# A change to a kernel

A Trainium2 kernel in Tile. Each change is traced through the code before it is run; then its result is given, and at the end why.

## The kernel

This version passes the check below. Parts that the changes do not touch are left out, as marked.

~~~python
from contextlib import ExitStack
import numpy as np
import concourse.bass as bass
import concourse.tile as tile
from concourse import mybir
from concourse._compat import with_exitstack
F32 = mybir.dt.float32
I32 = mybir.dt.int32
AF = mybir.ActivationFunctionType
ALU = mybir.AluOpType
# ... lines 11 to 17 stand in the diff
W = 256
HEADS = 4
DH = 32
NREL = 23
SCALE = DH ** -0.5
NEG = -1.0e30
NPAIR = 16
XC = 131
XW = 272
DEN_LOW, DEN_HIGH = 1.0e-24, 1.0e36
def host_constants():
    ident = np.eye(P, dtype=np.float32)
    gavg = np.zeros((P, P), np.float32)
    for g in range(P // 4):
        gavg[4 * g : 4 * g + 4, 4 * g : 4 * g + 4] = 0.25
    kb = np.zeros((HEADS, 32, 6, 10), np.float32)
    for c in range(10):
        kb[:, c, :, c] = 1.0
    for r in range(6):
        kb[:, 10 + r, r, :] = 1.0
    kb[:, 16, :, 6:] = NEG
    kb[:, 17, :, :4] = NEG
    flag = np.zeros((2, 4 * NPAIR * 4, 2, 4), np.float32)
    flag[0, :, 0] = 1.0
    flag[1, :, 1] = 1.0
    hot = np.zeros((HEADS, 32, 64), np.float32)
    for key in range(64):
        j, i = divmod(key, 6)
        if key < 60:
            if j < 6:
                hot[:, j, key] = 1.0
# ... lines 49 to 61 left out
    return {
# ... lines 63 to 66 left out
        "c_flag": flag.reshape(2, 4 * NPAIR, 32),
# ... lines 68 to 70 left out
class Norms:
# ... lines 72 to 75 left out
    def chunk(self, st, n, t):
        for c in range(t.shape[1] // 2):
            self.nc.vector.bn_stats(
                st[:, n + c, :], t[:, 2 * c : 2 * c + 2, :].rearrange("p a w -> p (a w)")
            )
    def group(self, st, ps_pool, name):
# ... lines 82 to 84 left out
        pm = ps_pool.tile([P, 512], F32, tag="pj", name=f"pm_{name}")
# ... lines 86 to 93 left out
        pv = ps_pool.tile([P, 512], F32, tag="pj", name=f"pv_{name}")
        nc.tensor.matmul(pv[:, 0:1], gavg, q, start=True, stop=True)
        v = small.tile([P, 1], F32, tag="v", name=f"v_{name}")
        nc.vector.tensor_scalar(v, pv[:, 0:1], 1e-5, None, ALU.add)
# ... lines 98 to 107 left out
def attention_fast(tc, io, x1_d, norm, st_x, st_y, tags, ends):
    nc = tc.nc
    x = io["x"]
    NB, _, H, _ = x.shape
    NS = H // 8
    NU = 2 * NB * NS
    with ExitStack() as l0:
        cst = l0.enter_context(tc.tile_pool(name="f_cst", bufs=1))
        ps_pj = l0.enter_context(tc.tile_pool(name="f_pj", bufs=4, space=PSUM))
        ps_s = l0.enter_context(tc.tile_pool(name="f_s", bufs=1, space=PSUM))
# ... lines 118 to 129 left out
        xn = [cst.tile([P, 2, 2, XC, 6], F32, tag=f"f_xn{i}", name=f"f_xn{i}") for i in range(2)]
        kt = [
# ... lines 132 to 134 left out
        vt = cst.tile([P, NPAIR, HEADS, 2, 33], F32, tag="f_vt", name="f_vt")
        sc = [ps_s.tile([P, 512], F32, tag=f"s{h}", name=f"f_s{h}") for h in range(HEADS)]
        xq = cst.tile([P, 4, 4, 4, 2 * NPAIR], F32, tag="f_xq", name="f_xq")
        wb = cst.tile([P, 4, 4, HEADS, 32], F32, tag="f_wb", name="f_wb")
        for i in range(2):
            nc.gpsimd.memset(xn[i], 0.0)
            for r in range(2):
                nc.gpsimd.memset(kt[r][i], 0.0)
        nc.gpsimd.memset(vt, 0.0)
        for c in range(2):
            nc.gpsimd.memset(vt[64 * c : 64 * c + 64, :, :, c, 32:33], 1.0)
        nc.gpsimd.memset(wb, 0.0)
        with ExitStack() as setup:
            sp = setup.enter_context(tc.tile_pool(name="f_setup", bufs=6))
            wq_nat = sp.tile([P, P], F32, tag="wq_nat", name="f_wq_nat", bufs=1)
            nc.sync.dma_start(wq_nat, io["w_q"])
            relT = sp.tile([P, 2 * NREL], F32, tag="relT", name="f_relT", bufs=1)
            nc.sync.dma_start(relT, io["relT"])
            g_rel = sp.tile([P, HEADS, 2 * NREL], F32, tag="g_rel", name="f_g_rel", bufs=1)
            for h in range(HEADS):
                pg = ps_pj.tile([P, 512], F32, tag="pj", name=f"f_pg_{h}")
                nc.tensor.matmul(
                    pg[:, : 2 * NREL], wq_nat[32 * h : 32 * h + 32, :],
                    relT[32 * h : 32 * h + 32, :], start=True, stop=True,
                )
                nc.scalar.mul(g_rel[:, h, :], pg[:, : 2 * NREL], SCALE)
            for t in range(4):
                o = 11 - 2 * t
                nc.scalar.copy(wb[:, t, 0, :, 0:6], g_rel[:, :, o : o + 11 : 2])
                nc.scalar.copy(wb[:, t, 0, :, 6:12], g_rel[:, :, o : o + 11 : 2])
                for t1 in range(1, 4):
                    nc.scalar.copy(wb[:, t, t1, :, 0:12], wb[:, t, 0, :, 0:12])
                o = NREL + 11 - 2 * t
                for t2 in range(4):
                    nc.scalar.copy(wb[:, t2, t, :, 12:18], g_rel[:, :, o : o + 11 : 2])
            for s in range(NS):
                t = sp.tile([P, 8, W], F32, tag="sx", name=f"f_sx_0_{s}")
                nc.sync.dma_start(t, x[0, :, 8 * s : 8 * s + 8, :])
                norm.chunk(st_x[0], 4 * s, t)
# ... lines 174 to 180 stand in the diff
            norm.chunk(st_x[b], 2 * c, t)
        def load_rows(k):
            b, s = divmod(k, NS)
            t = rawp.tile([P, 10, W], F32, tag="raw", name=f"f_raw_{k}")
            n = min(10, H - 8 * s)
            nc.sync.dma_start(t[:, 0:n, :], x[b, :, 8 * s : 8 * s + n, :])
            raws[k] = t
        def normalise(k):
            b, s = divmod(k, NS)
            if s == 0:
                norms[b] = norm.group(st_x[b], ps_pj, f"x{b}")
                st_y[b] = norm.new(f"st_y{b}", tags[(2 * b + 2) % 3])
                if b + 1 < NB:
                    st_x[b + 1] = norm.new(f"st_x{b + 1}", tags[(2 * b + 1) % 3])
            mean, rstd = norms[b]
            cur, prev = xn[k % 2], xn[(k + 1) % 2]
            cells = cur.rearrange("p r c j i -> p (r c) j i")
            if s == 0:
                nc.gpsimd.memset(cells[:, :, :, 0:1], 0.0)
                lo = 0
            else:
                nc.gpsimd.tensor_copy(
                    cells[:, :, :, 0:2], prev.rearrange("p r c j i -> p (r c) j i")[:, :, :, 4:6]
                )
                lo = 1
            hi = min(10, H - 8 * s) // 2
            rows = raws[k].rearrange("p (i r) (j c) -> p c r j i", r=2, c=2)
            for c in range(2):
                nc.vector.tensor_scalar(
                    cur[:, :, c, 1:129, 1 + lo : 1 + hi], rows[:, c, :, :, lo:hi], mean, rstd,
                    ALU.subtract, ALU.mult,
# ... lines 212 to 224 stand in the diff
                nc.tensor.matmul(
                    pk[:, : n * P], wkT, xt[:, r, c, 1:129, lo:hi], start=True, stop=True
                )
# ... lines 228 to 235 stand in the diff
            k, r = divmod(u, 2)
            q = wk.tile([P, 2, 512], F32, tag="q", name=f"f_q_{u}")
            qs[u] = q
            def part(c):
                pq = ps_pj.tile([P, 512], F32, tag="pj", name=f"f_pq_{u}_{c}")
                nc.tensor.matmul(
                    pq, wq_s, xn[k % 2][:, r, c, 1:129, 1:5], start=True, stop=True
                )
                nc.scalar.copy(q[:, c, :], pq)
            return [lambda c=c: part(c) for c in range(2)]
        def coefficients(k, t2):
            if t2 == 0:
                cfs[k] = wk.tile([P, 4, NPAIR, 2, 4, 4], F32, tag="cf", name=f"f_cf_{k}")
            cf = cfs[k].rearrange("p a n e b t -> p e b t (a n)")
            bank = []
            def part(t1):
                if t1 == 0:
                    bank.append(ps_pj.tile([P, 512], F32, tag="pj", name=f"f_pa_{k}_{t2}"))
                pa = bank[0]
                nc.tensor.matmul(
                    pa[:, P * t1 : P * t1 + P], wb[:, t2, t1].rearrange("p h x -> p (h x)"),
                    xq[:, t2, t1].rearrange("p a m -> p (a m)"), start=True, stop=True,
                )
                if t1 == 3:
                    by_e = pa.rearrange("p (t m e) -> p e t m", t=4, e=2)
                    nc.scalar.activation(
                        cf[:, 0, t2], by_e[:, 0], AF.Identity, bias=keep[:, 1:2], scale=keep[:, 0:1]
                    )
                    nc.vector.tensor_scalar(
                        cf[:, 1, t2], by_e[:, 1], keep[:, 2:3], keep[:, 3:4], ALU.mult, ALU.add
                    )
            return [lambda t=t: part(t) for t in range(4)]
        def values(u, j):
            k, r = divmod(u, 2)
            xt = xn[k % 2].rearrange("p r c j i -> p r c (j i)")
            bank = []
            def part(n):
                if n == 0:
                    bank.append(ps_pj.tile([P, 512], F32, tag="pj", name=f"f_pv_{u}_{j}"))
                pv = bank[0]
                for c in range(2):
                    o = 48 * (4 * j + n)
                    nc.tensor.matmul(
                        pv[64 * c : 64 * c + 64, P * n : P * n + P], xt[:, r, c, o : o + 64], wvT,
# ... lines 280 to 284 left out
                        (nc.vector.tensor_copy if c else nc.scalar.copy)(
                            vt[rows, 4 * j : 4 * j + 4, :, c, 0:32],
                            pv[rows].rearrange("p (n h d) -> p n h d", n=4, h=HEADS),
                        )
            return [lambda n=n: part(n) for n in range(4)]
        def biases(u):
            k, r = divmod(u, 2)
            for h in range(HEADS):
                rows = slice(32 * h, 32 * h + 32)
                for c in range(2):
                    nc.tensor.matmul(
                        sc[h][64 * c : 64 * c + 64, :], hot[rows, :],
                        cfs[k].rearrange("p a n e b t -> p a (n e b t)")[rows, 2 * r + c],
                        start=True, stop=False, skip_group_check=True,
                    )
        def scores(u, half):
            k, r = divmod(u, 2)
            keys_k = kt[r][k % 2].rearrange("p c j i -> p c (j i)")
            for n in range(8 * half, 8 * half + 8):
                for h in range(HEADS):
                    rows = slice(32 * h, 32 * h + 32)
                    for c in range(2):
                        nc.tensor.matmul(
                            sc[h][64 * c : 64 * c + 64, 32 * n : 32 * n + 32],
                            keys_k[rows, c, 48 * n : 48 * n + 64], qs[u][rows, c, 32 * n : 32 * n + 32],
                            start=False, stop=n == NPAIR - 1, skip_group_check=True,
                        )
            if half:
                pts[u] = wk.tile([P, HEADS, 512], F32, tag="p", name=f"f_p_{u}", bufs=1)
                for h in range(HEADS):
# ... lines 315 to 321 stand in the diff
            for lo, hi in ((0, 6), (6, 11), (11, NPAIR)):
                bank = ps_pj.tile([P, 512], F32, tag="pj", name=f"f_o_{u}_{lo}")
                po = bank[:, 0 : 66 * (hi - lo)].rearrange("p (n c d) -> p n c d", c=2, d=33)
                for n in range(lo, hi):
                    for h in range(HEADS):
                        nc.tensor.matmul(
                            po[32 * h : 32 * h + 32, n - lo], p[:, h, 32 * n : 32 * n + 32],
                            vt[:, n, h], start=True, stop=True,
                        )
                rc = rcs[0][:, r, lo:hi]
                nc.vector.reciprocal(rc, po[:, :, :, 32:33])
                nc.vector.tensor_tensor(
# ... lines 334 to 339 stand in the diff
                ots[u, c] = ot
            if r == 1:
                flat = rcs[0].rearrange("p a b c d -> p (a b c d)")
                ok = wk.tile([P, 4 * NPAIR], F32, tag="ok", name=f"f_ok_{k}")
                nc.vector.tensor_scalar(ok, flat, 1.0 / DEN_HIGH, None, ALU.is_ge)
                nc.vector.scalar_tensor_tensor(ok, flat, 1.0 / DEN_LOW, ok, ALU.is_le, ALU.mult)
                nc.vector.tensor_reduce(ends[:, k : k + 1], ok, AX.X, ALU.min)
# ... lines 347 to 353 stand in the diff
                nc.vector.tensor_tensor(
# ... lines 355 to 371 stand in the diff
            for u in range(NU + 1):
                k, r = divmod(u, 2)
# ... lines 374 to 403 stand in the diff
    nc = tc.nc
    NB, _, H, _ = io["x"].shape
    NS = H // 8
    with ExitStack() as l1:
        cst = l1.enter_context(tc.tile_pool(name="f_l1c", bufs=1))
        rawp = l1.enter_context(tc.tile_pool(name="f_raw1", bufs=4))
# ... lines 410 to 418 stand in the diff
        nc.sync.dma_start(w3, io["w3"])
        w4 = cst.tile([P, 3, 32], F32, tag="w4", name="w4")
        nc.sync.dma_start(w4, io["w4g"])
        sel = cst.tile([P, P], F32, tag="sel", name="sel")
        nc.sync.dma_start(sel, io["c_sel"])
        w1s = cst.tile([P, 2, P], F32, tag="w1s", name="w1s")
        nc.vector.tensor_add(w1s[:, 0], w1[:, 4], w1[:, 3])
        nc.vector.tensor_add(w1s[:, 1], w1[:, 2], w1[:, 1])
        xn = [cst.tile([P, 12, 260], F32, tag=f"xm{i}", name=f"xm{i}") for i in range(2)]
        for i in range(2):
            nc.gpsimd.memset(xn[i], 0.0)
        raws = {}
        def load_rows1(b, s):
            if s == 0:
                pre = rawp.tile([P, 8, W], F32, tag="raw", name=f"raw1_{b}_pre")
                nc.sync.dma_start(pre[:, 5:8, :], x1_d[b][0][:, 0:3, :])
                raws[b, -1] = pre
            t = rawp.tile([P, 8, W], F32, tag="raw", name=f"raw1_{b}_{s}")
            nc.sync.dma_start(t[:, 0:5, :], x1_d[b][s][:, 3:8, :])
            if s + 1 < NS:
                nc.sync.dma_start(t[:, 5:8, :], x1_d[b][s + 1][:, 0:3, :])
            raws[b, s] = t
        def normalise1(b, s, k, mean, rstd):
            cur, prev = xn[k % 2], xn[(k + 1) % 2]
            if s == 0:
                nc.gpsimd.memset(cur[:, 0:1, :], 0.0)
                nc.vector.tensor_scalar(
                    cur[:, 1:4, 2 : 2 + W], raws[b, -1][:, 5:8, :], mean, rstd, ALU.subtract, ALU.mult
                )
# ... lines 448 to 454 stand in the diff
                nc.gpsimd.memset(cur[:, 4 + n : 12, :], 0.0)
        norms = {}
        t1s, sms, p1s = {}, {}, {}
        def start_strip(k):
            b, s = divmod(k, NS)
            if s == 0:
                norms[b] = norm.group(st_y[b], ps_pj, f"y{b}")
            load_rows1(b, s)
            normalise1(b, s, k, *norms[b])
        def row_sums(k):
            s = k % NS
            xt = xn[k % 2]
            sms[k] = sm = tp.tile([P, 6, W], F32, tag="sm", name=f"sm_{k}")
            lo = 0 if s == 0 else 2
            if s > 0:
                nc.scalar.copy(sm[:, 0:2], sms[k - 1][:, 4:6])
            nc.vector.tensor_tensor(
                sm[:, lo:6], xt[:, 2 * lo : 12 : 2, 2 : 2 + W], xt[:, 2 * lo + 1 : 12 : 2, 2 : 2 + W],
                ALU.add,
            )
# ... lines 475 to 481 stand in the diff
                        pg[32 * j : 32 * j + 32, :], w4[:, tap, :],
                        xt[:, 2 * j + 1 : 2 * j + 3, 2 * tap : 2 * tap + W],
                        start=tap == 0, stop=tap == 2,
                    )
            t4 = wk.tile([P, 512], F32, tag="t4", name=f"t4_{k}")
            nc.scalar.copy(t4, pg)
            t3 = wk.tile([P, 8, W], F32, tag="t3", name=f"t3_{k}")
            y = wk.tile([P, 8, W], F32, tag="y", name=f"y_{k}")
            ts[k] = t4, t3, y
        def taps(name, n, terms):
            pa = ps_a.tile([P, 512], F32, tag="a", name=f"a_{name}")
            for i, (w, rows) in enumerate(terms):
                nc.tensor.matmul(pa[:, : n * W], w, rows, start=i == 0, stop=i == len(terms) - 1)
            return pa[:, : n * W].rearrange("p (r w) -> p r w", w=W)
        def first_rows(k):
            s = k % NS
            xt = xn[k % 2]
            t1s[k] = t1 = tp.tile([P, 10, W], F32, tag="t1", name=f"t1_{k}")
            p1s[k] = p1 = tp.tile([P, 5, W], F32, tag="p1", name=f"p1_{k}")
            if s == 0:
                nc.gpsimd.memset(t1[:, 0:1, :], 0.0)
                top = taps(
                    f"{k}_first", 1,
                    [(w1[:, tap], xt[:, tap - 1 : tap, 2 : 2 + W]) for tap in (2, 3, 4)],
                )
                nc.scalar.copy(t1[:, 1:2, :], top)
                top = taps(
                    f"{k}_p1", 1,
                    [(w1[:, 3 - 2 * i], xt[:, 3 - 2 * i : 4 - 2 * i, 2 : 2 + W]) for i in range(2)],
                )
                nc.scalar.copy(p1[:, 0:1], top)
            else:
                nc.scalar.copy(t1[:, 0:2, :], t1s[k - 1][:, 8:10, :])
                nc.scalar.copy(p1[:, 0:1], p1s[k - 1][:, 4:5])
            if s + 1 == NS:
                nc.gpsimd.memset(t1[:, 9:10, :], 0.0)
        def vertical(k, m):
            s = k % NS
            xt, sm, t1, p1 = xn[k % 2], sms[k], t1s[k], p1s[k]
            def rows(j):
                return xt[:, j : j + 3 : 2, 2 : 2 + W]
            pa = taps(f"{k}_p1_{m}", 2, [(w1[:, 3 - 2 * i], rows(2 * m + 1 - 2 * i)) for i in range(2)])
            nc.scalar.copy(p1[:, m - 1 : m + 1], pa)
            pa = taps(f"{k}_p0_{m}", 2, [(w1[:, 4 - 2 * i], rows(2 * m - 2 * i)) for i in range(3)])
            nc.vector.tensor_tensor(t1[:, 2 * m - 2 : 2 * m + 1 : 2, :], pa, p1[:, m - 2 : m], ALU.add)
            both = wk.tile([P, 2, W], F32, tag="both", name=f"both_{k}_{m}")
            nc.vector.tensor_tensor(both, pa, p1[:, m - 1 : m + 1], ALU.add)
            pa = taps(
                f"{k}_p2_{m}", 2,
                [(w, sm[:, m - i : m - i + 2]) for i, w in enumerate((w1s[:, 0], w1s[:, 1], w1[:, 0]))],
            )
            n = 1 if m == 4 and s + 1 == NS else 2
            nc.vector.tensor_tensor(
                t1[:, 2 * m - 1 : 2 * m + 2 * n - 2 : 2, :], pa[:, 0:n], both[:, 0:n], ALU.subtract
            )
            t3 = ts[k][1]
            j = 2 * m - 4
            nc.scalar.activation(t3[:, j : j + 4], t1[:, j : j + 4, :], AF.Copy, scale=w3[:, 0:1])
            for tap in (1, 2):
                nc.vector.scalar_tensor_tensor(
# ... lines 542 to 592 stand in the diff
    NS = H // 8
    with ExitStack() as ctx:
        glob = ctx.enter_context(tc.tile_pool(name="f_glob", bufs=1))
        dram = ctx.enter_context(tc.tile_pool(name="f_dram", bufs=1, space=DRAM))
        small = ctx.enter_context(tc.tile_pool(name="f_small", bufs=4))
        gavg = glob.tile([P, P], F32, tag="f_gavg", name="f_gavg")
        nc.sync.dma_start(gavg, io["c_gavg"])
        x1_d = [
            [dram.tile([P, 8, W], F32, tag=f"f_x1_{b}_{s}", name=f"f_x1_{b}_{s}") for s in range(NS)]
            for b in range(NB)
        ]
        norm = Norms(nc, glob, small, gavg, NS)
        tags = ("f_st0", "f_st1", "f_st2")
        st_x, st_y = {0: norm.new("f_st_x0", tags[0])}, {}
        ends = glob.tile([P, NB * NS], F32, tag="f_ends", name="f_ends")
        attention_fast(tc, io, x1_d, norm, st_x, st_y, tags, ends)
        good = in_range(tc, glob, ends)
        convolutions_fast(tc, io, x1_d, norm, st_y, out)
        count = nc.values_load(good, min_val=0, max_val=P)
    with tc.If(count < P):
        tile_halo_attention_then_conv(tc, io, out)
def in_range(tc, glob, ends):
    nc = tc.nc
    with ExitStack() as ctx:
        sp = ctx.enter_context(tc.tile_pool(name="f_range", bufs=1))
        ps = ctx.enter_context(tc.tile_pool(name="f_range_ps", bufs=1, space=PSUM))
        both = sp.tile([P, 1], F32, tag="both", name="both")
        nc.vector.tensor_reduce(both, ends, AX.X, ALU.min)
        ones = sp.tile([P, 1], F32, tag="ones", name="ones")
        nc.vector.memset(ones, 1.0)
# ... lines 623 to 628 left out
def tile_halo_attention_then_conv(ctx: ExitStack, tc: tile.TileContext, io, out):
    nc = tc.nc
    x = io["x"]
    NB, _, H, _ = x.shape
    NS = H // 8
    glob = ctx.enter_context(tc.tile_pool(name="glob", bufs=1))
    dram = ctx.enter_context(tc.tile_pool(name="dram", bufs=1, space=DRAM))
    small = ctx.enter_context(tc.tile_pool(name="small", bufs=4))
# ... lines 637 to 642 left out
    x1_d = [
        [dram.tile([P, 8, W], F32, tag=f"x1_{b}_{s}", name=f"x1_{b}_{s}") for s in range(NS)]
        for b in range(NB)
# ... lines 646 to 651 left out
    def group_norm(st, ps_pool, name):
        mv = small.tile([P, 2], F32, tag="mv", name=f"mv_{name}")
        nc.vector.bn_aggr(mv, st.rearrange("p n k -> p (n k)"))
        pm = ps_pool.tile([P, 512], F32, tag="pj", name=f"pm_{name}")
# ... lines 656 to 663 left out
        pv = ps_pool.tile([P, 512], F32, tag="pj", name=f"pv_{name}")
        nc.tensor.matmul(pv[:, 0:1], gavg, q, start=True, stop=True)
        v = small.tile([P, 1], F32, tag="v", name=f"v_{name}")
        nc.vector.tensor_scalar(v, pv[:, 0:1], 1e-5, None, ALU.add)
# ... lines 668 to 677 left out
    st_x, st_y = {0: new_stats("st_x0", "st0")}, {}
    with ExitStack() as l0:
        cst = l0.enter_context(tc.tile_pool(name="l0c", bufs=1))
        ps_pj = l0.enter_context(tc.tile_pool(name="ps_pj", bufs=3, space=PSUM))
        ps_s = l0.enter_context(tc.tile_pool(name="ps_s", bufs=2, space=PSUM))
        ps_t = l0.enter_context(tc.tile_pool(name="ps_t", bufs=1, space=PSUM))
        ps_o = l0.enter_context(tc.tile_pool(name="ps_o", bufs=1, space=PSUM))
# ... lines 685 to 696 left out
        xn = [cst.tile([P, 12, XW], F32, tag=f"xn{i}", name=f"xn{i}") for i in range(2)]
        kt = [cst.tile([P, 4, 6, 130], F32, tag=f"kt{i}", name=f"kt{i}") for i in range(2)]
        qbd = [cst.tile([P, NPAIR, HEADS, 4, 8], F32, tag=f"qbd{i}", name=f"qbd{i}") for i in range(2)]
        abd = cst.tile([P, 4, NPAIR, HEADS, 4, 8], F32, tag="abd", name="abd")
        xu = [cst.tile([P, NPAIR, 6, 10], F32, tag=f"xu{i}", name=f"xu{i}") for i in range(2)]
        pt = [cst.tile([P, 8, 64], F32, tag=f"pt{i}", name=f"pt{i}") for i in range(3)]
        vt = [cst.tile([P, 4, HEADS, 33], F32, tag=f"vt{i}", name=f"vt{i}") for i in range(3)]
        for i in range(2):
            nc.gpsimd.memset(xn[i], 0.0)
            nc.gpsimd.memset(kt[i], 0.0)
# ... lines 707 to 715 left out
        setup = ctx.enter_context(ExitStack())
        sp = setup.enter_context(tc.tile_pool(name="setup", bufs=1))
# ... lines 718 to 722 left out
        for h in range(HEADS):
            pg = ps_pj.tile([P, 512], F32, tag="pj", name=f"pg_{h}")
            nc.tensor.matmul(
                pg[:, : 2 * NREL], wq_nat[32 * h : 32 * h + 32, :], relT[32 * h : 32 * h + 32, :],
                start=True, stop=True,
            )
            nc.scalar.mul(g_rel[:, h, :], pg[:, : 2 * NREL], SCALE)
        nc.gpsimd.memset(wb, 0.0)
        for t1 in range(4):
            for e in range(2):
                for t2 in range(4):
                    o = 11 - 2 * t2
                    nc.vector.tensor_copy(
                        wb[:, t1, 4 * e + t2, :, 4 * e : 4 * e + 6], g_rel[:, :, o : o + 11 : 2]
                    )
                    o = NREL + 11 - 2 * t1
                    nc.vector.tensor_copy(wb[:, t1, 4 * e + t2, :, 10:16], g_rel[:, :, o : o + 11 : 2])
# ... lines 740 to 744 left out
        rawp = l0.enter_context(tc.tile_pool(name="raw", bufs=3))
        x1p = l0.enter_context(tc.tile_pool(name="x1", bufs=3))
        wk = l0.enter_context(tc.tile_pool(name="wk", bufs=2))
        def stats_chunk(b, c):
            t = rawp.tile([P, 4, W], F32, tag="sx", name=f"sx_{b}_{c}", bufs=2)
            nc.sync.dma_start(t, x[b, :, 4 * c : 4 * c + 4, :])
            chunk_stats(st_x[b], 2 * c, t)
        raws = {}
        def load_rows(b, s):
            if s == 0:
                pre = rawp.tile([P, 2, W], F32, tag="pre", name=f"raw_{b}_pre", bufs=1)
                nc.sync.dma_start(pre, x[b, :, 0:2, :])
                raws[b, -1] = pre
            t = rawp.tile([P, 8, W], F32, tag="raw", name=f"raw_{b}_{s}")
            n = min(8, H - 8 * s - 2)
            nc.sync.dma_start(t[:, 0:n, :], x[b, :, 8 * s + 2 : 8 * s + 2 + n, :])
            raws[b, s] = t
        def normalise(b, s, k, mean, rstd):
            cur, prev = xn[k % 2], xn[(k + 1) % 2]
            if s == 0:
                nc.gpsimd.memset(cur[:, 0:2, :], 0.0)
                nc.vector.tensor_scalar(
                    cur[:, 2:4, 2 : 2 + W], raws[b, -1], mean, rstd, ALU.subtract, ALU.mult
                )
            else:
                nc.gpsimd.tensor_copy(cur[:, 0:4, 0:260], prev[:, 8:12, 0:260])
            n = min(8, H - 8 * s - 2)
            nc.vector.tensor_scalar(
                cur[:, 4 : 4 + n, 2 : 2 + W], raws[b, s][:, 0:n, :], mean, rstd, ALU.subtract, ALU.mult
            )
            if n < 8:
                nc.gpsimd.memset(cur[:, 4 + n : 12, :], 0.0)
        def keys(b, s, k):
            cur, prev = kt[k % 2], kt[(k + 1) % 2]
            xt = xn[k % 2]
            if s > 0:
                nc.gpsimd.tensor_copy(cur[:, :, 0:2, :], prev[:, :, 4:6, :])
            for ab in range(4):
                r, c = ab // 2, ab % 2
                for lo, hi in ((0, 2), (2, 6)) if s == 0 else ((2, 6),):
                    n = hi - lo
                    pk = ps_pj.tile([P, 512], F32, tag="pj", name=f"pk_{k}_{ab}_{lo}")
                    nc.tensor.matmul(
                        pk[:, : n * P], wkT, xt[:, 2 * lo + r : 2 * hi : 2, 2 + c : 2 + W : 2],
                        start=True, stop=True,
                    )
                    nc.scalar.copy(
                        cur[:, ab, lo:hi, 1:129], pk[:, : n * P].rearrange("p (r c) -> p r c", c=P)
                    )
        def unfold(k, ab):
            r, c = ab // 2, ab % 2
            xv = xn[k % 2].rearrange("p r (k c) -> p k r c", c=16)
            nc.gpsimd.tensor_copy(xu[ab % 2][:, :, :, 0:8], xv[:, 0:NPAIR, r : r + 11 : 2, c : c + 15 : 2])
            nc.gpsimd.tensor_copy(xu[ab % 2][:, :, :, 8:10], xv[:, 1 : NPAIR + 1, r : r + 11 : 2, c : c + 3 : 2])
        def biases(k):
            xv = xn[k % 2].rearrange("p r (k c) -> p r c k", c=16)
            for t1 in range(4):
                pa = ps_pj.tile([P, 512], F32, tag="pj", name=f"pa_{k}_{t1}")
                for v in range(8):
                    col = 2 + 8 * (v // 4) + 2 * (v % 4)
                    c, k0 = col % 16, col // 16
                    nc.tensor.matmul(
                        pa[:, 64 * v : 64 * v + 64],
                        wb[:, t1, v].rearrange("p h r -> p (h r)"),
                        xv[:, 2 + 2 * t1 : 4 + 2 * t1, c : c + 2, k0 : k0 + NPAIR],
# ... lines 810 to 816 left out
        def queries(k, ab):
            r, c = ab // 2, ab % 2
            pq = ps_pj.tile([P, 512], F32, tag="pj", name=f"pq_{k}_{ab}")
            nc.tensor.matmul(
                pq, wq_s, xn[k % 2][:, 2 + r : 10 : 2, 2 + c : 2 + W : 2], start=True, stop=True
# ... lines 822 to 827 left out
        def values(i):
            k, g = divmod(i, 8)
            ab, half = divmod(g, 2)
            pv = ps_pj.tile([P, 512], F32, tag="pj", name=f"pv_{i}")
            for j in range(8):
                r0 = 64 * (j % 2)
                nc.tensor.matmul(
                    pv[r0 : r0 + 60, P * (j // 2) : P * (j // 2) + P],
                    xu[ab % 2][:, 8 * half + j].rearrange("p r c -> p (r c)"), wvT, start=True, stop=True,
# ... lines 837 to 842 left out
        def scores(i):
            k, g = divmod(i, 8)
            ab, half = divmod(g, 2)
            ps = ps_s.tile([P, 8, 64], F32, tag="s", name=f"s_{i}")
            for j in range(8):
                c0 = 8 * (8 * half + j)
                dst = ps[:, j, 0:60]
                nc.tensor.matmul(
                    dst, qbd[ab % 2][:, 8 * half + j].rearrange("p h t v -> p (h t v)"),
                    kt[k % 2][:, ab, :, c0 : c0 + 10], start=True, stop=False,
                )
                nc.tensor.matmul(
                    dst, abd[:, ab, 8 * half + j].rearrange("p h t v -> p (h t v)"), kb,
                    start=False, stop=True,
                )
            mx = wk.tile([P, 8, 1], F32, tag="mx", name=f"mx_{i}")
# ... lines 859 to 862 left out
        pts = {}
        def transposes(i):
# ... lines 865 to 868 left out
            t = wk.tile([P, 4, P], F32, tag="ptT", name=f"ptT_{i}")
# ... lines 870 to 873 left out
            pts[i] = t
        po = {}
        def attend(i):
            half = i % 2
            if half == 0:
                for par in range(2):
                    po[par] = ps_o.tile([P, 8, 33], F32, tag=f"o{par}", name=f"o_{i}_{par}")
            t = pts.pop(i)
            v = vt[i % 3]
            for j in range(4):
                for par in range(2):
                    r0 = 64 * par
                    for h in range(HEADS):
                        nc.tensor.matmul(
                            po[par][32 * h : 32 * h + 32, 4 * half + j, :],
# ... lines 889 to 892 left out
        ots = {}
        def head_outputs(i):
            on = wk.tile([P, 8, 2, 32], F32, tag="on", name=f"on_{i}", bufs=1)
            for par in range(2):
                rc = wk.tile([P, 8, 1], F32, tag="rc", name=f"rc_{i}_{par}")
                nc.vector.reciprocal(rc, po[par][:, :, 32:33])
                nc.vector.tensor_tensor(
                    on[:, :, par, :], po[par][:, :, 0:32], rc.to_broadcast([P, 8, 32]), ALU.mult
                )
            ot = wk.tile([P, 512], F32, tag="ot", name=f"ot_{i}")
            nc.vector.transpose(ot, on.rearrange("p a b d -> p (a b d)"))
            ots[i] = ot
        x1s = {}
        def project(i, b, s):
            k, g = divmod(i, 8)
            ab = g // 2
            r, c = ab // 2, ab % 2
            if c == 0:
                x1s[0] = x1p.tile([P, 4, W], F32, tag="x1", name=f"x1_{k}_{r}")
            x1 = x1s[0]
            ot = ots.pop(i)
            py = ps_pj.tile([P, 512], F32, tag="pj", name=f"py_{i}")
            nc.tensor.matmul(
                py, woT, ot.rearrange("p (n t q) -> p t n q", n=NPAIR, t=4), start=True, stop=True
            )
            pr = py.rearrange("p (t c) -> p t c", t=4)
            above = raws[b, s - 1] if s == 0 else raws[b, s - 1][:, 6:8, :]
            nc.vector.tensor_tensor(x1[:, 0, c:W:2], pr[:, 0, :], above[:, r, c:W:2], ALU.add)
            nc.vector.tensor_tensor(
                x1[:, 1:4, c:W:2], pr[:, 1:4, :], raws[b, s][:, r:6:2, c:W:2], ALU.add
            )
            if c == 1:
                nc.gpsimd.dma_start(x1_d[b][s][:, r:8:2, :], x1)
                chunk_stats(st_y[b], 4 * s + 2 * r, x1)
            if ab == 3:
                del raws[b, s - 1]
        norms = {}
        def prepare(k):
            b, s = divmod(k, NS)
            if s == 0:
                norms[b] = group_norm(st_x[b], ps_pj, f"x{b}")
                st_y[b] = new_stats(f"st_y{b}", f"st{(2 * b + 2) % 3}")
                if b + 1 < NB:
                    st_x[b + 1] = new_stats(f"st_x{b + 1}", f"st{(2 * b + 1) % 3}")
            normalise(b, s, k, *norms[b])
            keys(b, s, k)
        last = NB * NS * 8
        load_rows(0, 0)
        for i in range(last + 4):
            k, g = divmod(i, 8)
            b, s = divmod(k, NS)
            if i < last:
# ... lines 945 to 948 left out
                if g in (1, 3) and b + 1 < NB:
                    stats_chunk(b + 1, 2 * s + g // 2)
# ... lines 951 to 954 left out
            if 0 <= i - 2 < last:
# ... lines 956 to 958 left out
            if 0 <= i - 1 < last:
                transposes(i - 1)
            if i < last:
# ... lines 962 to 965 left out
            if g == 2 and k + 1 < NB * NS:
                load_rows((k + 1) // NS, (k + 1) % NS)
            if g == 5 and k + 1 < NB * NS:
                prepare(k + 1)
    with ExitStack() as l1:
        cst = l1.enter_context(tc.tile_pool(name="l1c", bufs=1))
        rawp = l1.enter_context(tc.tile_pool(name="raw1", bufs=4))
        tp = l1.enter_context(tc.tile_pool(name="t1", bufs=2))
        wk = l1.enter_context(tc.tile_pool(name="wk1", bufs=2))
        ps_pj = l1.enter_context(tc.tile_pool(name="ps_pj1", bufs=1, space=PSUM))
        ps_a = l1.enter_context(tc.tile_pool(name="ps_a", bufs=3, space=PSUM))
        ps_b = l1.enter_context(tc.tile_pool(name="ps_b", bufs=3, space=PSUM))
# ... lines 978 to 983 left out
        xn = [cst.tile([P, 12, 260], F32, tag=f"xm{i}", name=f"xm{i}") for i in range(2)]
        for i in range(2):
            nc.gpsimd.memset(xn[i], 0.0)
        raws = {}
        def load_rows1(b, s):
            if s == 0:
                pre = rawp.tile([P, 8, W], F32, tag="raw", name=f"raw1_{b}_pre")
                nc.sync.dma_start(pre[:, 5:8, :], x1_d[b][0][:, 0:3, :])
                raws[b, -1] = pre
            t = rawp.tile([P, 8, W], F32, tag="raw", name=f"raw1_{b}_{s}")
            nc.sync.dma_start(t[:, 0:5, :], x1_d[b][s][:, 3:8, :])
            if s + 1 < NS:
                nc.sync.dma_start(t[:, 5:8, :], x1_d[b][s + 1][:, 0:3, :])
            raws[b, s] = t
        def normalise1(b, s, k, mean, rstd):
            cur, prev = xn[k % 2], xn[(k + 1) % 2]
            if s == 0:
                nc.gpsimd.memset(cur[:, 0:1, :], 0.0)
                nc.vector.tensor_scalar(
                    cur[:, 1:4, 2 : 2 + W], raws[b, -1][:, 5:8, :], mean, rstd, ALU.subtract, ALU.mult
                )
            else:
                nc.gpsimd.tensor_copy(cur[:, 0:4, :], prev[:, 8:12, :])
            n = 8 if s + 1 < NS else 5
            nc.vector.tensor_scalar(
                cur[:, 4 : 4 + n, 2 : 2 + W], raws[b, s][:, 0:n, :], mean, rstd, ALU.subtract, ALU.mult
            )
            if n < 8:
                nc.gpsimd.memset(cur[:, 4 + n : 12, :], 0.0)
        norms = {}
        t1s = {}
        def start_strip(k):
            b, s = divmod(k, NS)
            if s == 0:
                norms[b] = group_norm(st_y[b], ps_pj, f"y{b}")
            load_rows1(b, s)
            normalise1(b, s, k, *norms[b])
        start_strip(0)
        for k in range(NB * NS):
            b, s = divmod(k, NS)
            xt = xn[k % 2]
            t1 = tp.tile([P, 10, W], F32, tag="t1", name=f"t1_{k}")
            if s == 0:
                nc.gpsimd.memset(t1[:, 0:1, :], 0.0)
                pa = ps_a.tile([P, 512], F32, tag="a", name=f"a_{k}_first")
                for tap in (2, 3, 4):
                    nc.tensor.matmul(
                        pa[:, 0:W], w1[:, tap, :], xt[:, tap - 1, 2 : 2 + W],
# ... lines 1032 to 1039 left out
            for j in (2, 4, 6, 8):
                n = 1 if j == 8 and s + 1 == NS else 2
                pa = ps_a.tile([P, 512], F32, tag="a", name=f"a_{k}_{j}")
                for tap in range(5):
                    nc.tensor.matmul(
                        pa[:, : n * W], w1[:, tap, :], xt[:, j - 2 + tap : j - 2 + tap + n, 2 : 2 + W],
# ... lines 1046 to 1048 left out
            t3 = wk.tile([P, 8, W], F32, tag="t3", name=f"t3_{k}")
            nc.scalar.activation(t3, t1[:, 0:8, :], AF.Copy, scale=w3[:, 0:1])
            for tap in (1, 2):
                nc.vector.scalar_tensor_tensor(
                    t3, t1[:, tap : tap + 8, :], w3[:, tap : tap + 1], t3, ALU.mult, ALU.add
                )
            y = wk.tile([P, 8, W], F32, tag="y", name=f"y_{k}")
            for j in range(0, 8, 2):
                pb = ps_b.tile([P, 512], F32, tag="b", name=f"b_{k}_{j}")
                for tap in range(3):
                    nc.tensor.matmul(
                        pb, w4[:, tap, :], xt[:, j + 1 : j + 3, 2 * tap : 2 * tap + W],
                        start=tap == 0, stop=tap == 2,
                    )
                nc.vector.tensor_tensor(
                    y[:, j : j + 2, :].rearrange("p r w -> p (r w)"), pb,
                    t3[:, j : j + 2, :].rearrange("p r w -> p (r w)"), ALU.mult,
                )
            nc.gpsimd.tensor_tensor(y[:, 0:3, :], y[:, 0:3, :], raws[b, s - 1][:, 5:8, :], ALU.add)
            nc.gpsimd.tensor_tensor(y[:, 3:8, :], y[:, 3:8, :], raws[b, s][:, 0:5, :], ALU.add)
            nc.gpsimd.dma_start(out[b, :, 8 * s : 8 * s + 8, :], y)
            del raws[b, s - 1]
            if k + 1 < NB * NS:
# ... lines 1072 to 1105 left out
~~~

## The check

Each version is built for the chip and then run in the instruction-level simulator with its race detector on. The run must end, and the outputs must be finite and agree with the reference within bounds. A version can fail by a data race, a semaphore race, a deadlock, NaN or inf, wrong values, a read of memory that it has not written, or a refusal by the build. The simulator fills memory that was never written with NaN and refuses most reads of bytes that still belong to an earlier tile. Tile gives a tile its slot at its first write; tiles of one tag take their slots in the order in which the code first writes them, while other ready work may be reordered; a deadlock over slots is found when the kernel is built.

## Change 1, to the kernel above

~~~diff
--- before.py
+++ after.py
@@ -11,7 +11,6 @@
 AX = mybir.AxisListType
 PSUM = bass.MemoryType.PSUM
 DRAM = bass.MemoryType.DRAM
-PE = mybir.EngineType.PE
 EngineType = mybir.EngineType
 ORDERED = {EngineType.PE, EngineType.DVE, EngineType.Activation, EngineType.Pool, EngineType.SP}
 P = 128
@@ -174,7 +173,7 @@
         rawp = l0.enter_context(tc.tile_pool(name="f_raw", bufs=4))
         x1p = l0.enter_context(tc.tile_pool(name="f_x1", bufs=2))
         wk = l0.enter_context(tc.tile_pool(name="f_wk", bufs=2))
-        raws, norms, qs, cfs, pts, ots, rcs = ({} for _ in range(7))
+        raws, norms, qs, cfs, pts, ots, rcs, ons, x1s = ({} for _ in range(9))
         def stats_chunk(b, c):
             t = rawp.tile([P, 4, W], F32, tag="sx", name=f"f_sx_{b}_{c}", bufs=2)
             nc.sync.dma_start(t, x[b, :, 4 * c : 4 * c + 4, :])
@@ -212,13 +211,18 @@
                 )
             if hi < 5:
                 nc.gpsimd.memset(cells[:, :, :, 1 + hi : 6], 0.0)
-            by_place = cells[:, :, 1:129, 1:5].rearrange("p a (m b) i -> p b i a m", b=4)
-            for t2 in range(4):
-                nc.gpsimd.tensor_copy(xq[:, t2], by_place[:, t2])
+        def by_place(k, columns):
+            cells = xn[k % 2].rearrange("p r c j i -> p (r c) j i")[:, :, 1:129, 1:5]
+            for t2 in columns:
+                nc.gpsimd.tensor_copy(xq[:, t2], cells.rearrange("p a (m b) i -> p b i a m", b=4)[:, t2])
+        def old_keys(u):
+            k, r = divmod(u, 2)
+            if k % NS > 0:
+                nc.gpsimd.tensor_copy(kt[r][k % 2][:, :, :, 0:2], kt[r][(k + 1) % 2][:, :, :, 4:6])
         def keys(u):
             k, r = divmod(u, 2)
             s = k % NS
-            cur, prev, xt = kt[r][k % 2], kt[r][(k + 1) % 2], xn[k % 2]
+            cur, xt = kt[r][k % 2], xn[k % 2]
             def part(c, lo, hi):
                 n = hi - lo
                 pk = ps_pj.tile([P, 512], F32, tag="pj", name=f"f_pk_{u}_{c}_{lo}")
@@ -228,8 +232,6 @@
                 nc.scalar.copy(
                     cur[:, c, 1:129, lo:hi], pk[:, : n * P].rearrange("p (j i) -> p j i", i=n)
                 )
-            if s > 0:
-                nc.gpsimd.tensor_copy(cur[:, :, :, 0:2], prev[:, :, :, 4:6])
             parts = [(c, 0, 2) for c in range(2)] if s == 0 else []
             return [lambda p=p: part(*p) for p in parts + [(c, 2, 6) for c in range(2)]]
         def queries(u):
@@ -315,7 +317,7 @@
                     nc.scalar.activation(pts[u][:, h], sc[h], AF.Exp)
         def attend(u):
             p = pts.pop(u)
-            on = wk.tile([P, 2, NPAIR, 32], F32, tag="on", name=f"f_on_{u}", bufs=1)
+            ons[0] = on = wk.tile([P, 2, NPAIR, 32], F32, tag="on", name=f"f_on_{u}", bufs=1)
             k, r = divmod(u, 2)
             if r == 0:
                 rcs[0] = wk.tile([P, 2, NPAIR, 2, 1], F32, tag="rc", name=f"f_rc_{k}")
@@ -334,6 +336,9 @@
                     on[:, :, lo:hi].rearrange("p c n d -> p n c d"), po[:, :, :, 0:32],
                     rc.to_broadcast([P, hi - lo, 2, 32]), ALU.mult,
                 )
+        def turn(u):
+            k, r = divmod(u, 2)
+            on = ons[0]
             for c in range(2):
                 ot = wk.tile([P, 512], F32, tag=f"ot{c}", name=f"f_ot_{u}_{c}", bufs=1)
                 nc.vector.transpose(ot, on[:, c].rearrange("p n d -> p (n d)"))
@@ -347,7 +352,7 @@
         def project(u):
             k, r = divmod(u, 2)
             b, s = divmod(k, NS)
-            x1 = x1p.tile([P, 4, W], F32, tag="x1", name=f"f_x1_{u}")
+            x1s[u] = x1 = x1p.tile([P, 4, W], F32, tag="x1", name=f"f_x1_{u}")
             for c in range(2):
                 py = ps_pj.tile([P, 512], F32, tag="pj", name=f"f_py_{u}_{c}")
                 nc.tensor.matmul(py, woT, ots.pop((u, c)), start=True, stop=True)
@@ -355,17 +360,20 @@
                     x1[:, :, c:W:2], py.rearrange("p (m t) -> p t m", t=4), raws[k][:, r:8:2, c:W:2],
                     ALU.add,
                 )
-            nc.gpsimd.dma_start(x1_d[b][s][:, r:8:2, :], x1)
-            norm.chunk(st_y[b], 4 * s + 2 * r, x1)
+            nc.sync.dma_start(x1_d[b][s][:, r:8:2, :], x1)
             if r == 1:
                 del raws[k]
+        def result_stats(u):
+            k, r = divmod(u, 2)
+            norm.chunk(st_y[k // NS], 4 * (k % NS) + 2 * r, x1s.pop(u))
         def emit(parts):
             for f in parts:
                 f()
         load_rows(0)
         load_rows(1)
-        with tc.manual_schedule(engines={PE}):
+        with tc.manual_schedule(engines=ORDERED):
             normalise(0)
+            by_place(0, range(4))
             emit(keys(0) + queries(0))
             for t2 in range(4):
                 emit(coefficients(0, t2))
@@ -374,30 +382,38 @@
                 b, s = divmod(k, NS)
                 if u == NU:
                     project(u - 1)
+                    result_stats(u - 1)
                     break
-                more = k + 1 < NB * NS
+                later, more = u + 1 < NU, k + 1 < NB * NS
                 if r == 0:
                     if k + 2 < NB * NS:
                         load_rows(k + 2)
                     if more:
                         normalise(k + 1)
-                if b + 1 < NB and s + 1 < NS:
-                    stats_chunk(b + 1, 2 * s + r)
-                    if u < 2:
-                        stats_chunk(b + 1, 2 * NS - 2 + u)
+                if more:
+                    by_place(k + 1, (2 * r, 2 * r + 1))
+                if later:
+                    old_keys(u + 1)
                 biases(u)
                 scores(u, 0)
                 for j in range(4):
                     emit(values(u, j))
                 scores(u, 1)
-                if u + 1 < NU:
+                if b + 1 < NB and s + 1 < NS:
+                    stats_chunk(b + 1, 2 * s + r)
+                    if u < 2:
+                        stats_chunk(b + 1, 2 * NS - 2 + u)
+                if later:
                     emit(keys(u + 1))
                 if u > 0:
                     project(u - 1)
                 attend(u)
                 if more:
                     emit(coefficients(k + 1, 2 * r) + coefficients(k + 1, 2 * r + 1))
-                if u + 1 < NU:
+                turn(u)
+                if u > 0:
+                    result_stats(u - 1)
+                if later:
                     emit(queries(u + 1))
                 del qs[u]
 def convolutions_fast(tc, io, x1_d, norm, st_y, out):
@@ -410,9 +426,8 @@
         tp = l1.enter_context(tc.tile_pool(name="f_t1", bufs=2))
         wk = l1.enter_context(tc.tile_pool(name="f_wk1", bufs=2))
         ps_pj = l1.enter_context(tc.tile_pool(name="f_ps_pj1", bufs=1, space=PSUM))
-        ps_a = l1.enter_context(tc.tile_pool(name="f_ps_a", bufs=4, space=PSUM))
-        ps_g = l1.enter_context(tc.tile_pool(name="f_ps_g", bufs=1, space=PSUM))
-        ps_b = l1.enter_context(tc.tile_pool(name="f_ps_b", bufs=2, space=PSUM))
+        ps_a = l1.enter_context(tc.tile_pool(name="f_ps_a", bufs=3, space=PSUM))
+        ps_b = l1.enter_context(tc.tile_pool(name="f_ps_b", bufs=1, space=PSUM))
         w1 = cst.tile([P, 5, P], F32, tag="w1", name="w1")
         nc.sync.dma_start(w1, io["w1T"])
         w3 = cst.tile([P, 3], F32, tag="w3", name="w3")
@@ -448,7 +463,7 @@
             else:
                 nc.scalar.copy(cur[:, 0:4, :], prev[:, 8:12, :])
             n = 8 if s + 1 < NS else 5
-            nc.gpsimd.tensor_scalar(
+            nc.vector.tensor_scalar(
                 cur[:, 4 : 4 + n, 2 : 2 + W], raws[b, s][:, 0:n, :], mean, rstd, ALU.subtract, ALU.mult
             )
             if n < 8:
@@ -475,7 +490,7 @@
         ts = {}
         def unfold(k):
             xt = xn[k % 2]
-            pg = ps_g.tile([P, 512], F32, tag="g", name=f"g_{k}")
+            pg = ps_pj.tile([P, 512], F32, tag="pj", name=f"g_{k}")
             for tap in range(3):
                 for j in range(4):
                     nc.tensor.matmul(
@@ -542,51 +557,46 @@
                     t3[:, j : j + 4], t1[:, j + tap : j + tap + 4, :], w3[:, tap : tap + 1],
                     t3[:, j : j + 4], ALU.mult, ALU.add,
                 )
-        def spread(k, half):
+        def spread(k):
             t4 = ts[k][0]
             banks = []
-            for j in (2 * half, 2 * half + 1):
-                pb = ps_b.tile([P, 512], F32, tag="b", name=f"b_{k}_{j}")
+            for j in range(4):
+                pb = ps_b.tile([P, 512], F32, tag=f"b{j}", name=f"b_{k}_{j}")
                 nc.tensor.matmul(
                     pb, sel[32 * j : 32 * j + 32, :], t4[32 * j : 32 * j + 32, :], start=True, stop=True
                 )
                 banks.append(pb)
             return banks
-        def combine(k, half, banks):
+        def combine(k, banks):
             b, s = divmod(k, NS)
-            t4, t3, y = ts[k]
-            for j, pb in zip((2 * half, 2 * half + 1), banks):
+            t4, t3, y = ts.pop(k)
+            for j, pb in enumerate(banks):
                 nc.vector.tensor_tensor(
                     y[:, 2 * j : 2 * j + 2, :].rearrange("p r w -> p (r w)"), pb,
                     t3[:, 2 * j : 2 * j + 2, :].rearrange("p r w -> p (r w)"), ALU.mult,
                 )
-            if half == 0:
-                nc.gpsimd.tensor_tensor(y[:, 0:3, :], y[:, 0:3, :], raws[b, s - 1][:, 5:8, :], ALU.add)
-                nc.gpsimd.tensor_tensor(y[:, 3:4, :], y[:, 3:4, :], raws[b, s][:, 0:1, :], ALU.add)
-            else:
-                nc.gpsimd.tensor_tensor(y[:, 4:8, :], y[:, 4:8, :], raws[b, s][:, 1:5, :], ALU.add)
-                nc.sync.dma_start(out[b, :, 8 * s : 8 * s + 8, :], y)
-                del raws[b, s - 1], ts[k]
+            nc.gpsimd.tensor_tensor(y[:, 0:3, :], y[:, 0:3, :], raws[b, s - 1][:, 5:8, :], ALU.add)
+            nc.gpsimd.tensor_tensor(y[:, 3:8, :], y[:, 3:8, :], raws[b, s][:, 0:5, :], ALU.add)
+            nc.sync.dma_start(out[b, :, 8 * s : 8 * s + 8, :], y)
+            del raws[b, s - 1]
         with tc.manual_schedule(engines=ORDERED):
             start_strip(0)
             row_sums(0)
-            last = None
+            banks = None
             for k in range(NB * NS):
                 more = k + 1 < NB * NS
                 unfold(k)
                 first_rows(k)
                 if more:
                     start_strip(k + 1)
-                if last:
-                    combine(k - 1, 1, last)
+                if banks:
+                    combine(k - 1, banks)
                 vertical(k, 2)
-                left = spread(k, 0)
                 if more:
                     row_sums(k + 1)
                 vertical(k, 4)
-                combine(k, 0, left)
-                last = spread(k, 1)
-            combine(NB * NS - 1, 1, last)
+                banks = spread(k)
+            combine(NB * NS - 1, banks)
 def kernel_body(tc, io, out):
     nc = tc.nc
     NB, _, H, _ = io["x"].shape
~~~

### Trace

1. The hunks, in order.
- H1: the name `PE` is removed.
- H2: dicts `ons`, `x1s` are added.
- H3: the `xq` copies leave `normalise` for `by_place(k, columns)`; the halo copy into `kt[r][k % 2]` leaves `keys` for `old_keys(u)`.
- H4: the halo copy is removed from `keys`.
- H5, H6: `attend` stores `on` in `ons[0]`; the transposes (tags `ot0`, `ot1`, bufs=1) and the `ok` test move to `turn(u)`.
- H7, H8: `x1` (tag `x1`, bufs=2) is kept in `x1s`; its store moves to `nc.sync`; its statistics move to `result_stats`; the attention schedule is fixed for `ORDERED`.
- H9: the loop order changes; `stats_chunk` moves behind `scores(u, 1)`.
- H10: the convolution PSUM pools become pj 1, a 3, b with bufs=1.
- H11: `normalise1` moves from GpSimd to VectorE.
- H12: `pg` takes tag `pj` of `ps_pj`.
- H13: `spread` uses tags `b0`..`b3`; `combine` handles a whole strip, one trip late.

2. `PE`: its one printed use, `engines={PE}`, is replaced in H8. Other uses could only be in lines left out.

3. `xq`: does `coefficients` read the strip it is named for? The prologue runs `by_place(0, range(4))`, then `coefficients(0, t2)` for t2 = 0..3. At u=0, `normalise(1)` precedes `by_place(1, (0, 1))`, and later in the trip come `coefficients(1, 0)`, `(1, 1)`, which read `xq[:, t2, t1]` for t2 = 0, 1. At u=1 columns 2, 3 are written, then read. At u=2 `by_place(2, (0, 1))` overwrites columns whose strip-1 readers ran at u=0. On the last strip `more` is false for both calls. Every column is written before its read.

4. `old_keys(u + 1)` writes `kt[r][k % 2][..., 0:2]` from `kt[r][(k + 1) % 2][..., 4:6]`. At u=0 the target is u=1, k=0, and `k % NS > 0` is false. At u=1 the target is u=2: it writes `kt[0][1]` from `kt[0][0]`, filled by `keys(0)` in the prologue. At u=2 it writes `kt[1][1]` from `kt[1][0]`, filled by `keys(1)` at u=0. At u=3 it writes `kt[0][0]`, last read by `scores(0)`, from `kt[0][1]`, filled by `keys(2)` at u=1. Could it overwrite keys in use? `scores(u)` reads `kt[r]` of the other parity than u+1, so the tiles differ. At s=0, `parts = [(c, 0, 2) ...]` writes rows 0:2 itself.

5. `on`, `ot`: `turn(u)` follows `attend(u)` in the same trip, so `ons[0]` is that trip's tile, with pairs 0..15 written by the three ranges. With `ot` at bufs=1, `turn(u)` needs `ot` of u-1 released; `project(u - 1)` pops it earlier in the trip. `attend(u + 1)` needs `on` released by `turn(u)`, also earlier. `rcs[0]` is replaced only at `r == 0`, after the `r == 1` read in `turn`.

6. `x1` slots: trip u writes `x1` of u-1 in `project(u - 1)` and its last engine read is `result_stats(u - 1)` in the same trip. At u = NU both calls run for NU-1. Two slots suffice. Is `st_y[k // NS]` present? `normalise` creates `st_y[b]` at s=0, before any `project` of that image; the chunk index `4 * (k % NS) + 2 * r` equals the old one.

7. Statistics tags, bufs=1. `st_x0` has tag 0; `normalise(0)` makes `st_y0` tag 2 and `st_x1` tag 1. `normalise(NS)` makes `st_y1` tag 1 and, if NB > 2, `st_x2` tag 0. `st_y1` is first written by `result_stats(2NS)`, after `norm.group(st_x[1])` at u = 2NS-2 has read `st_x1`. Are all chunks of `st_x1` in by then? Trips u = 0..2NS-3 give chunks 0..2NS-3, and u < 2 gives 2NS-2 and 2NS-1. The moved call still falls before trip 2NS-2.

8. Fixed order on all engines: can the SP queue block on a slot freed only later? Tag `raw` has 4 slots. At u=2k, `load_rows(k + 2)` finds raws k-1, k, k+1 live: raw k-1 is last read by `project(2k - 1)` later in this trip. That makes four tiles, and the slot taken is that of k-2, last read in trip 2k-2. Tag `sx` has 2 slots; each load is followed by its own `bn_stats`, so u=0 fills both and u=1 reuses tiles already read in code order. The `x1` store waits on VectorE adds written before it. The `pj` tiles (4 slots) are each evacuated within the function or parts list that writes them. Tag `q` has 2 slots: `queries(u + 1)` follows `scores(u)`. Tag `cf` has 2 slots: `cfs[k + 1]` is first written at u=2k, when k-1 was last read by `biases(2k - 1)`. No wait points forward.

9. `x1_d` is a pool tile, so the store from SP and the later loads in `load_rows1` are tracked accesses to one tile; no cast is involved, fp32 to fp32. The rows `r:8:2` of the two stores are disjoint.

10. PSUM space in the convolution: pj 1 + a 3 + b0..b3 4 = 8 banks, each [P, 512] fp32 = 2 KiB. The Trainium skill, PSUM — Partial Sum Buffer, gives 8 banks per partition. `in_range` closes its pool before `convolutions_fast` opens these. The total fits exactly.

11. `pg` in the single `pj` slot. `start_strip(0)` writes `pm`, then `pv`, under the same tag; the printed `tensor_scalar(v, pv[:, 0:1], ...)` reads `pv` before `unfold(0)`. The readers of `pm` lie in lines left out; bufs=1 on this pool is unchanged. `nc.scalar.copy(t4, pg)` frees `pg` inside `unfold`, ahead of `start_strip(k + 1)`, where group tiles return at k+1 = NS. The four groups sit on `pg[32 * j : 32 * j + 32]`, one quadrant each, opened by `start=tap == 0`, so stale bits from `pm`/`pv` are cleared per quadrant.

12. `spread`: four matmuls from row tiles at partitions 0, 32, 64, 96. The same page warns that different row tiles must not share a bank; tags `b0`..`b3` give four live tiles in four banks. `spread(k)` needs the banks of k-1, read by `combine(k - 1, banks)` earlier in trip k. `ps_a` with 3 slots: each `taps` result is last read before the third later one is written, the `p0` tile by two adds ahead of `p2`.

13. Late `combine`. It reads t3 rows 0:4 from `vertical(k, 2)` (j=0) and 4:8 from `vertical(k, 4)` (j=4). Tags `t4`, `t3`, `y` have 2 slots; `y` of k is first written in trip k+1, `t3` of k after `combine(k - 1)`. Does tag `raw` (4 slots) hold one more strip? In trip k, `start_strip(k + 1)` precedes `combine(k - 1)`, which now reads raws k-2 and k-1. Trip 0: pre, 0, 1. Trip 1: pre, 0, 1, 2, four. Middle trips: k-2, k-1, k, k+1, four.

14. The image boundary, k = NS-1, for NB > 1. Live tiles are (b, NS-3), (b, NS-2), (b, NS-1). `load_rows1(b + 1, 0)` writes `pre` and then `t`: five tiles against four slots. Tile (b, NS-3) is last read by `y[:, 0:3, :] + raws[b, s - 1][:, 5:8, :]` in `combine(NS - 2)`, written after `start_strip(NS)`. The old `half == 0` combine read it a trip earlier, leaving four. The load of `t` therefore waits for that GpSimd add. The add needs `y` from the VectorE multiplies in `combine`. On VectorE, which `ORDERED` fixes, those stand behind `normalise1`'s `nc.vector.tensor_scalar(cur[:, 4 : 4 + n, ...], raws[b, s][:, 0:n, :], ...)`, which reads `t`. The cycle is load, normalise, multiply, add, slot release, load.

15. Weighing. The attention changes and the PSUM changes close. Step 14 gives a cycle over `raw` slots on every schedule once NB ≥ 2; NB is not printed, though the code for image b+1 points to more than one image. The build should report this deadlock before any run.

Verdict before the run: it deadlocks (chance of passing: 8 in 100).

### Result

The version deadlocked.

~~~text
DeadlockException: Deadlock detected!
Tile raw1_1_0_42936 (needed by I-42937, InstDMACopy from kernel.py::452) is waiting for a slot of tag 'raw' of pool 'f_raw1' (bufs=4); all of that tag's slots are held by raw1_0_29_42663, raw1_0_30_42745, raw1_0_31_42827, raw1_1_pre_42934.
Tile a_31_p0_4_42974 (needed by I-42975, InstMatmult from kernel.py::509) is waiting for a slot of tag 'a' of pool 'f_ps_a' (bufs=3); all of that tag's slots are held by a_31_p0_2_42953, a_31_p1_4_42970, a_31_p2_2_42960.
If the tiles on a line above must be live at the same time, raise bufs= for their tag or give some of them another tag.
  line 1112, in kernel: with tile.TileContext(nc) as tc:
~~~

## Trying a fix

Step 14 found it: raw1_1_0 needs a fifth `raw` slot beside raw1_0_29, 30, 31 and raw1_1_pre, so NS = 32 and k = 31. The a_31_p0_4 line only follows, its adds standing behind `normalise1`. A fifth slot keeps the late `combine`.

~~~diff
--- before.py
+++ after.py
@@ -423,5 +423,5 @@
     with ExitStack() as l1:
         cst = l1.enter_context(tc.tile_pool(name="f_l1c", bufs=1))
-        rawp = l1.enter_context(tc.tile_pool(name="f_raw1", bufs=4))
+        rawp = l1.enter_context(tc.tile_pool(name="f_raw1", bufs=5))
         tp = l1.enter_context(tc.tile_pool(name="f_t1", bufs=2))
         wk = l1.enter_context(tc.tile_pool(name="f_wk1", bufs=2))
~~~

With five slots, raw1_1_0 takes the one of strip 28, last read by `combine(28)` in trip 29. In trip 32, strips 30, 31, pre, 0 and 1 again make five, and strip 29 is already free. The slot costs 8 KiB per partition; the printed convolution tiles come to roughly 150 KiB of about 208. Left-out tiles, or a fault hidden behind the deadlock, are the remaining risk. Chance of passing: 90 in 100.

The patched version passed the check.

The run confirms that a fifth slot clears both message lines with `f_ps_a` at three; it was not run on a chip. The patch cures the fault, keeps every hunk and gives up 8 KiB per partition. By the code, `combine` ahead of `start_strip` is another place. One slip: strip 28 is last read by `combine(29)` in trip 30, through `raws[b, s - 1][:, 5:8, :]`. The `a` line also needs more than adds: `a_31_p0_2` is released by two VectorE adds and `a_31_p2_2` by a VectorE subtract, all behind `normalise1`, and `a_31_p1_4` by a ScalarE copy that stands behind the `t3` activation of `vertical(31, 2)`, which waits for rows of `t1` from VectorE.

## Why change 1 failed

The rule is the message's: a tile waits while all slots of its tag are held. The fixed engine order, from `engines=ORDERED`, makes that wait a cycle, since the releasing GpSimd add needs VectorE multiplies that are queued behind a consumer of the blocked load. Before the change, `combine(k, 0, left)` made the `raws[b, s - 1]` read one trip earlier, so four tiles sufficed even though `start_strip(k + 1)` came first there too.

On a chip. The build stops while the instructions are being ordered, so no program exists and nothing reaches a chip.

The trace in hindsight. Step 14 decided it, and its cycle matches the code. One clause of step 4 holds only for the rows written: rows 0:2 of `kt[0][0]` are last read by `scores(0)`, but the tile itself is read again at u=1, where `old_keys(2)` copies its rows 4:6; the step's conclusion stands. The message settles step 15's doubt, since `raw1_1_0` shows a second image. Its words "on every schedule" are too wide: the cycle needs the fixed VectorE order, and with `combine` ahead of `start_strip` four slots would do. Step 12's count of three `a` slots stands, since the patched version keeps `bufs=3`. Steps 2 and 11 rested on left-out lines (other uses of `PE`, the readers of `pm`), and step 7 assumed the pool behind `norm.new` without saying so; the patched version keeps all three unchanged. The runs showed no second fault.

To carry over. When a change moves the last read of a tile to a later trip under a fixed engine order, recount the live tiles of that tag in every kind of trip, above all in a boundary trip that loads an extra tile, such as `pre` at a new image. If the count exceeds `bufs`, check whether the releasing read, or anything it waits for, is queued behind a consumer of the blocked load.
